# A change to a kernel

A Trainium2 kernel in Tile for eight cores. Each change is traced through the code before it is run; then its result is given, and at the end why.

## The inputs

From the reference program:

~~~python
kernel_name = 'mk_conv_preact_d2_conv_nhwc512_r2_6c1608'
~~~

The reference program's inputs, by name, type and shape, before any split over the cores:

~~~text
x: bfloat16 [8, 32, 32, 256]
L0_conv_qkv_w: bfloat16 [768, 256]
L0_conv_qkv_b: bfloat16 [768]
L0_conv_bias_table: bfloat16 [225, 16]
L1_conv_W: bfloat16 [256, 256]
L1_conv_b: bfloat16 [256]
~~~

## The kernel

This version passes the check below.

~~~python
import numpy as np
import ml_dtypes
from concourse import mybir
import concourse.bass as bass
from concourse.replica_groups import get_cc_xor_peer_info
ALU = mybir.AluOpType
ACT = mybir.ActivationFunctionType
BF = mybir.dt.bfloat16
F32 = mybir.dt.float32
GROUP = [list(range(8))]
def input_shard_spec():
    return {"x": (None, ("core_a", "core_b"), "hbm", None)}
def _consts():
    perm = np.zeros((128, 128), np.float32)
    for w in range(2):
        for ri in range(8):
            for ci in range(8):
                perm[ri * 16 + w * 8 + ci, w * 64 + ri * 8 + ci] = 1.0
    ident = np.eye(128, dtype=np.float32)
    ones = np.ones((128, 128), np.float32)
    row0 = np.zeros((128, 128), np.float32)
    row0[0] = 1.0
    sel = np.zeros((128, 128), np.float32)
    for j in range(64):
        for w in range(2):
            sel[(7 - j // 8) * 15 + 7 - j % 8, w * 64 + j] = 1.0
    bfc = np.concatenate([ident, perm, ones, row0, sel], axis=1).astype(ml_dtypes.bfloat16)
    gm = np.kron(np.eye(16), np.full((8, 8), 1.0 / 8192.0)).astype(np.float32)
    half = (np.arange(128) % 32 < 16).astype(np.float32)
    f = np.zeros((128, 132), np.float32)
    f[:, :128] = gm
    f[:, 128] = half
    f[:, 129] = 1.0 - half
    f[:, 130] = 1e-5
    mask = np.zeros((8, 128, 64), np.float32)
    for core in range(8):
        for w in range(2):
            wr, wc = core // 2, 2 * (core % 2) + w
            reg = np.zeros((8, 8))
            if wr == 3:
                reg[4:, :] += 2
            if wc == 3:
                reg[:, 4:] += 1
            reg = reg.reshape(64)
            mask[core, w * 64:(w + 1) * 64] = -100.0 * (reg[:, None] != reg[None, :])
    return bfc, f, mask.astype(ml_dtypes.bfloat16)
def kernel(tc, ins, outs):
    nc = tc.nc
    out = outs[0]
    x = ins["x"]
    qkv_w, qkv_b = ins["L0_conv_qkv_w"], ins["L0_conv_qkv_b"]
    btab, lw, lb = ins["L0_conv_bias_table"], ins["L1_conv_W"], ins["L1_conv_b"]
    bfc_np, fc_np, mask_np = _consts()
    bfc_d = nc.inline_tensor(bfc_np, name="c_bf")
    fc_d = nc.inline_tensor(fc_np, name="c_f32")
    mask_d = nc.inline_tensor(mask_np, name="c_mask")
    db = [nc.dram_tensor(f"db{t}", [32, 32, 256], BF) for t in range(8)]
    pid = nc.sync.partition_id()
    with (
        tc.sbuf_pool(name="const", bufs=1) as cp,
        tc.sbuf_pool(name="work", bufs=2) as wp,
        tc.psum_pool(name="spsum", bufs=1) as sp,
        tc.psum_pool(name="wpsum", bufs=4) as pp,
    ):
        nc.scalar.preload_act_table_set("natural_log_exp_and_others")
        xs = cp.tile([128, 8, 256], BF, name="xs")
        xr = x.rearrange("t ri ci c -> (ri ci) t c")
        nc.sync.dma_start(out=xs[:, 0:4, :], in_=xr[:, 0:4, :])
        nc.scalar.dma_start(out=xs[:, 4:8, :], in_=xr[:, 4:8, :])
        bfc = cp.tile([128, 640], BF, name="bfc")
        nc.sync.dma_start(out=bfc[:], in_=bfc_d[:])
        fc = cp.tile([128, 132], F32, name="fc")
        nc.scalar.dma_start(out=fc[:], in_=fc_d[:])
        wraw = cp.tile([128, 6, 256], BF, name="wraw")
        nc.sync.dma_start(out=wraw[:], in_=qkv_w.rearrange("(a p) c -> p a c", p=128))
        bg = cp.tile([113, 1024], BF, name="bg")
        bsrc = btab[:, :].tensor
        for lo, n in ((0, 112), (112, 1)):
            nc.gpsimd.dma_start(
                out=bg[lo:lo + n, :].rearrange("p (a b) -> p a b", a=8),
                in_=bass.AP(tensor=bsrc, offset=lo * 16, ap=[[16, n], [240, 8], [1, 128]]))
        mk = cp.tile([128, 64], BF, name="mk")
        nc.sync.dma_start(out=mk[:], in_=mask_d[bass.ds(pid, 1)].rearrange("a p f -> (a p) f"))
        lraw = cp.tile([128, 2, 256], BF, name="lraw")
        nc.scalar.dma_start(out=lraw[:], in_=lw.rearrange("(a p) c -> p a c", p=128))
        qb = cp.tile([128, 2], BF, name="qb")
        with nc.allow_non_contiguous_dma(reason="256 bias values"):
            nc.sync.dma_start(out=qb[:], in_=qkv_b[0:256].rearrange("(a p) -> p a", p=128))
        vb = cp.tile([128, 256], BF, name="vb")
        nc.scalar.dma_start(out=vb[:], in_=bass.AP(tensor=qkv_b[:].tensor, offset=512, ap=[[0, 128], [1, 256]]))
        lbr = cp.tile([128, 256], BF, name="lbr")
        nc.sync.dma_start(out=lbr[:], in_=bass.AP(tensor=lb[:].tensor, offset=0, ap=[[0, 128], [1, 256]]))
        ident, perm = bfc[:, 0:128], bfc[:, 128:256]
        ones_c, row0 = bfc[:, 256:257], bfc[:, 384:512]
        gm, m_e, m_o, eps = fc[:, 0:128], fc[:, 128:129], fc[:, 129:130], fc[:, 130:131]
        vx = [cp.tile([128, 16, 17], BF, name=f"vx{i}") for i in range(4)]
        for v in vx:
            nc.gpsimd.memset(v[:], 1.0)
        xp = cp.tile([128, 8, 256], BF, name="xp")
        x1 = cp.tile([128, 8, 256], BF, name="x1")
        wT = cp.tile([128, 2, 768], BF, name="wT")
        lT = cp.tile([128, 2, 256], BF, name="lT")
        bm = cp.tile([128, 4, 256], BF, name="bm")
        rz = cp.tile([128, 8, 16], F32, name="rz")
        gat1 = cp.tile([128, 8, 32], F32, name="gat1")
        gat2 = [cp.tile([128, 8, 8], F32, name=f"gat2_{p}") for p in range(4)]
        def bank(name, dt=F32):
            return pp.tile([128, 512 if dt == F32 else 1024], dt, name=name, tag="wk")
        def rstd_chain(name, src, n, r, nmr):
            s = wp.tile([128, 2, n], F32, name=name + "s")
            nc.vector.tensor_copy(s[:], src)
            v = wp.tile([128, n], F32, name=name + "v")
            nc.vector.tensor_tensor(out=v[:], in0=s[:, 0, :], in1=s[:, 0, :], op=ALU.mult)
            nc.vector.tensor_tensor(out=v[:], in0=s[:, 1, :], in1=v[:], op=ALU.subtract)
            nc.scalar.activation(out=v[:], in_=v[:], func=ACT.Ln, bias=eps)
            nc.scalar.activation(out=r, in_=v[:], func=ACT.Exp, scale=-0.5)
            nc.vector.scalar_tensor_tensor(out=nmr, in0=s[:, 0, :], scalar=-1.0, in1=r, op0=ALU.mult, op1=ALU.mult)
        with tc.collective(
            replica_groups=GROUP,
            shared_outs=[d[:] for d in db] + [gat1[:]] + [g[:] for g in gat2],
            sems=13,
        ) as cc:
            sq = cp.tile([128, 8, 256], BF, name="sq")
            nc.vector.tensor_tensor(out=sq[:, 0:4, :], in0=xs[:, 0:4, :], in1=xs[:, 0:4, :], op=ALU.mult)
            nc.vector.tensor_tensor(out=sq[:, 4:8, :], in0=xs[:, 4:8, :], in1=xs[:, 4:8, :], op=ALU.mult)
            ps = bank("stat1")
            for t in range(8):
                for k, s in enumerate((xs, sq)):
                    for hf in range(2):
                        col = k * 16 + hf * 8 + t
                        nc.tensor.matmul(ps[:, col:col + 1], lhsT=s[:, t, hf * 128:(hf + 1) * 128], rhs=ones_c, start=True, stop=True)
            st1 = cp.tile([128, 32], F32, name="st1")
            nc.vector.tensor_copy(st1[:], ps[:, 0:32])
            inc = cc.remote_dma_broadcast_einops(gat1[:], st1[:], remote_sem=cc.sems[0], repeat="R p f -> S p R f")
            cc.wait_inc(cc.sems[0], inc, acquire=[gat1[:]])
            for hf in range(2):
                ps = bank("wtp", BF)
                for a in range(6):
                    nc.tensor.transpose(ps[:, a * 128:(a + 1) * 128], wraw[:, a, hf * 128:(hf + 1) * 128], ident)
                nc.vector.tensor_scalar(out=wT[:, hf, 0:256], in0=ps[:, 0:256], scalar1=0.25, scalar2=None, op0=ALU.mult)
                nc.scalar.copy(wT[:, hf, 256:768], ps[:, 256:768])
            ps = bank("ltp", BF)
            for hf in range(2):
                for a in range(2):
                    nc.tensor.transpose(ps[:, hf * 256 + a * 128:hf * 256 + (a + 1) * 128], lraw[:, a, hf * 128:(hf + 1) * 128], ident)
            nc.scalar.copy(lT[:], ps[:, 0:512].rearrange("p (a b) -> p a b", a=2))
            qs = cp.tile([128, 2], F32, name="qs")
            nc.vector.tensor_scalar(out=qs[:], in0=qb[:], scalar1=0.25, scalar2=None, op0=ALU.mult)
            for ib in range(2):
                ps = bank("bsel")
                nc.tensor.matmul(ps[:], lhsT=bfc[0:113, 512:640], rhs=bg[:, ib * 512:(ib + 1) * 512], start=True, stop=True)
                bgv = ps[:].rearrange("p (i tt g eo) -> p g tt eo i", tt=2, g=4, eo=2)
                bmv = bm[:].rearrange("p g (tt eo i) -> p g tt eo i", tt=2, eo=2)
                for g in range(4):
                    for tt in range(2):
                        nc.vector.tensor_tensor(
                            out=bmv[:, g, tt, :, ib * 32:(ib + 1) * 32], in0=bgv[:, g, tt],
                            in1=mk[:, None, ib * 32:(ib + 1) * 32].to_broadcast([128, 2, 32]), op=ALU.add)
            for p in range(4):
                ps = bank("xpp")
                nc.tensor.matmul(ps[:], lhsT=perm, rhs=xs[:, 2 * p:2 * p + 2, :].rearrange("p a b -> p (a b)"), start=True, stop=True)
                nc.scalar.copy(xp[:, 2 * p:2 * p + 2, :], ps[:].rearrange("p (a b) -> p a b", a=2))
            ps = bank("g1")
            for r in range(8):
                nc.tensor.matmul(ps[:, 0:32], lhsT=gm, rhs=gat1[:, r, :], start=(r == 0), stop=(r == 7))
            r1 = cp.tile([128, 16], F32, name="r1")
            n1 = cp.tile([128, 16], F32, name="n1")
            rstd_chain("c1", ps[:, 0:32].rearrange("p (k f) -> p k f", k=2), 16, r1[:], n1[:])
            vstate = None
            for p in range(4):
                ps = bank("xT", BF)
                for im in range(2):
                    for hf in range(2):
                        j = hf * 2 + im
                        nc.tensor.transpose(ps[:, j * 128:(j + 1) * 128], xs[:, 2 * p + im, hf * 128:(hf + 1) * 128], perm)
                xn = wp.tile([128, 2, 256], BF, name="xn")
                for im in range(2):
                    for hf in range(2):
                        j, c = hf * 2 + im, hf * 8 + 2 * p + im
                        nc.scalar.activation(out=xn[:, hf, im * 128:(im + 1) * 128], in_=ps[:, j * 128:(j + 1) * 128], func=ACT.Identity, scale=r1[:, c:c + 1], bias=n1[:, c:c + 1])
                psq, psk, psv = bank("q"), bank("k"), bank("v")
                for dst, base in ((psq, 0), (psk, 256)):
                    for tt in range(2):
                        for hf in range(2):
                            nc.tensor.matmul(dst[:, tt * 256:(tt + 1) * 256], lhsT=wT[:, hf, base + tt * 128:base + (tt + 1) * 128], rhs=xn[:, hf, :], start=(hf == 0), stop=(hf == 1))
                for im in range(2):
                    for hf in range(2):
                        nc.tensor.matmul(psv[:, im * 256:(im + 1) * 256], lhsT=xn[:, hf, im * 128:(im + 1) * 128], rhs=wT[:, hf, 512:768], start=(hf == 0), stop=(hf == 1))
                q = wp.tile([128, 2, 256], BF, name="q")
                nc.vector.tensor_tensor(out=q[:], in0=psq[:].rearrange("p (a b) -> p a b", a=2), in1=qs[:, :, None].to_broadcast([128, 2, 256]), op=ALU.add)
                keo = wp.tile([128, 2, 512], BF, name="keo")
                for eo, m in enumerate((m_e, m_o)):
                    nc.scalar.activation(out=keo[:, eo, :], in_=psk[:], func=ACT.Copy, scale=m)
                vt = [vx[(2 * p + im) % 4] for im in range(2)]
                for im in range(2):
                    nc.vector.tensor_tensor(out=vt[im][:, :, 0:16], in0=psv[:, im * 256:(im + 1) * 256].rearrange("p (h d) -> p h d", h=16), in1=vb[:].rearrange("p (h d) -> p h d", h=16), op=ALU.add)
                sb = [sp.tile([128, 2, 4, 64], F32, name=f"sb{g}") for g in range(4)]
                at = [wp.tile([128, 2, 4, 64], BF, name=f"at{g}") for g in range(4)]
                for g in range(4):
                    nc.tensor.matmul(sb[g][:].rearrange("p a b c -> p a (b c)"), lhsT=ident, rhs=bm[:, g, None, :].to_broadcast([128, 2, 256]), start=True, stop=False, skip_group_check=True)
                for im in range(2):
                    for tt in range(2):
                        for eo in range(2):
                            for w in range(2):
                                for g in range(4):
                                    o = tt * 256 + im * 128 + w * 64
                                    nc.tensor.matmul(
                                        sb[g][w * 64:(w + 1) * 64, im, tt * 2 + eo, :],
                                        lhsT=keo[g * 32:(g + 1) * 32, eo, o:o + 64],
                                        rhs=q[g * 32:(g + 1) * 32, tt, im * 128 + w * 64:im * 128 + w * 64 + 64],
                                        start=False, stop=True, skip_group_check=True)
                for g in range(4):
                    nc.scalar.activation(out=at[g][:], in_=sb[g][:], func=ACT.Exp)
                av = [bank("av0"), bank("av1")]
                for ph in range(2):
                    for g in range(4):
                        for tt in range(2):
                            for eo in range(2):
                                h = tt * 8 + g * 2 + eo
                                for im in range(2):
                                    w = ph ^ im
                                    nc.tensor.matmul(
                                        av[im][w * 64:(w + 1) * 64, h * 17:h * 17 + 17],
                                        lhsT=at[g][w * 64:(w + 1) * 64, im, tt * 2 + eo, :],
                                        rhs=vt[im][w * 64:(w + 1) * 64, h, :], start=True, stop=True)
                y = wp.tile([128, 2, 256], BF, name="y")
                for im in range(2):
                    a3 = av[im][:, 0:272].rearrange("p (h d) -> p h d", h=16)
                    nc.vector.reciprocal(rz[:, 2 * p + im, :], a3[:, :, 16])
                    nc.vector.tensor_tensor(out=y[:, im, :].rearrange("p (h d) -> p h d", h=16), in0=a3[:, :, 0:16], in1=rz[:, 2 * p + im, :, None].to_broadcast([128, 16, 16]), op=ALU.mult)
                x1p = x1[:, 2 * p:2 * p + 2, :]
                nc.vector.tensor_tensor(out=x1p, in0=y[:], in1=xp[:, 2 * p:2 * p + 2, :], op=ALU.add)
                sq1 = wp.tile([128, 2, 256], BF, name="sq1")
                nc.gpsimd.tensor_tensor(out=sq1[:], in0=x1p, in1=x1p, op=ALU.mult)
                ps = bank("stat2")
                for im in range(2):
                    for hf in range(2):
                        for k in range(2):
                            s = x1[:, 2 * p + im, hf * 128:(hf + 1) * 128] if k == 0 else sq1[:, im, hf * 128:(hf + 1) * 128]
                            col = k * 4 + hf * 2 + im
                            nc.tensor.matmul(ps[:, col:col + 1], lhsT=s, rhs=ones_c, start=True, stop=True)
                st2 = wp.tile([128, 8], F32, name="st2")
                nc.vector.tensor_copy(st2[:], ps[:, 0:8])
                inc = cc.remote_dma_broadcast_einops(gat2[p][:], st2[:], remote_sem=cc.sems[1 + p], repeat="R p f -> S p R f")
                cc.wait_inc(cc.sems[1 + p], inc, acquire=[gat2[p][:]])
                psx = bank("x1T", BF)
                for im in range(2):
                    for hf in range(2):
                        j = hf * 2 + im
                        nc.tensor.transpose(psx[:, j * 128:(j + 1) * 128], x1[:, 2 * p + im, hf * 128:(hf + 1) * 128], ident)
                ps = bank("g2")
                for r in range(8):
                    nc.tensor.matmul(ps[:, 0:8], lhsT=gm, rhs=gat2[p][:, r, :], start=(r == 0), stop=(r == 7))
                r2 = wp.tile([128, 4], F32, name="r2")
                n2 = wp.tile([128, 4], F32, name="n2")
                rstd_chain("c2", ps[:, 0:8].rearrange("p (k f) -> p k f", k=2), 4, r2[:], n2[:])
                x1n = wp.tile([128, 2, 256], BF, name="x1n")
                for im in range(2):
                    for hf in range(2):
                        j = hf * 2 + im
                        nc.scalar.activation(out=x1n[:, hf, im * 128:(im + 1) * 128], in_=psx[:, j * 128:(j + 1) * 128], func=ACT.Identity, scale=r2[:, j:j + 1], bias=n2[:, j:j + 1])
                psh = bank("h")
                for im in range(2):
                    t = 2 * p + im
                    h = psh[:, im * 256:(im + 1) * 256]
                    nc.tensor.matmul(h, lhsT=row0, rhs=lbr[:], start=True, stop=False)
                    for hf in range(2):
                        nc.tensor.matmul(h, lhsT=x1n[:, hf, im * 128:(im + 1) * 128], rhs=lT[:, hf, :], start=False, stop=(hf == 1))
                    ut = wp.tile([128, 256], F32, name="u")
                    u = ut[:]
                    if t == 0:
                        nc.vector.tensor_copy(u, h)
                    else:
                        nc.vector.scalar_tensor_tensor(out=u, in0=vstate[:], scalar=0.5, in1=h, op0=ALU.mult, op1=ALU.add)
                    o = wp.tile([128, 256], BF, name="o")
                    if t < 7:
                        vstate = wp.tile([128, 256], F32, name="vs")
                        nc.vector.scalar_tensor_tensor(out=vstate[:], in0=u, scalar=2.0, in1=u, op0=ALU.is_lt, op1=ALU.mult)
                    nc.vector.scalar_tensor_tensor(out=o[:], in0=u, scalar=2.0, in1=x1[:, t, :], op0=ALU.is_ge, op1=ALU.add)
                    for arm in tc.SwitchCoreId(engines=[mybir.EngineType.Pool], n=128):
                        r = arm.logical % 8
                        pe = get_cc_xor_peer_info(arm.logical, r)
                        dst = db[t].rearrange("(wr ri) (b w ci) c -> wr b w ri ci c", wr=4, b=2, w=2)[r // 2][r % 2]
                        cc.remote_dma(dst, o[:], remote_sem=cc.sems[5 + t], pid=pe.peer_pid, routing_id=pe.peer_routing_id, dma_engine_mask=pe.peer_dma_mask)
                        if r == 0:
                            n = sum(bin(get_cc_xor_peer_info(arm.logical + k, k).peer_dma_mask).count("1") for k in range(8))
                            cc.wait_inc(cc.sems[5 + t], n, acquire=[db[t][:]])
                    nc.sync.dma_start(
                        out=out[t].rearrange("h w c -> (h w c)").rearrange("(a b) -> a b", a=64),
                        in_=db[t].rearrange("h w c -> (h w c)").rearrange("(a b) -> a b", a=64), cond=(pid == 0))
~~~

## The check

Each version is built for the chip and then run in the instruction-level simulator with its race detector on. The run must end, and the outputs must be finite and agree with the reference within bounds. A version can fail by a data race, a semaphore race, a deadlock, NaN or inf, wrong values, a read of memory that it has not written, or a refusal by the build. The simulator fills memory that was never written with NaN and refuses most reads of bytes that still belong to an earlier tile. Tile gives a tile its slot at its first write; tiles of one tag take their slots in the order in which the code first writes them, while other ready work may be reordered; a deadlock over slots is found when the kernel is built.

## Change 1, to the kernel above

~~~diff
--- before.py
+++ after.py
@@ -2,6 +2,7 @@
 import ml_dtypes
 from concourse import mybir
 import concourse.bass as bass
+from concourse.masks import make_identity
 from concourse.replica_groups import get_cc_xor_peer_info
 ALU = mybir.AluOpType
 ACT = mybir.ActivationFunctionType
@@ -9,22 +10,12 @@
 F32 = mybir.dt.float32
 GROUP = [list(range(8))]
 def input_shard_spec():
-    return {"x": (None, ("core_a", "core_b"), "hbm", None)}
+    return {"x": (None, "hbm", ("core_a", "core_b"), None)}
 def _consts():
-    perm = np.zeros((128, 128), np.float32)
-    for w in range(2):
-        for ri in range(8):
-            for ci in range(8):
-                perm[ri * 16 + w * 8 + ci, w * 64 + ri * 8 + ci] = 1.0
-    ident = np.eye(128, dtype=np.float32)
-    ones = np.ones((128, 128), np.float32)
-    row0 = np.zeros((128, 128), np.float32)
-    row0[0] = 1.0
     sel = np.zeros((128, 128), np.float32)
     for j in range(64):
         for w in range(2):
             sel[(7 - j // 8) * 15 + 7 - j % 8, w * 64 + j] = 1.0
-    bfc = np.concatenate([ident, perm, ones, row0, sel], axis=1).astype(ml_dtypes.bfloat16)
     gm = np.kron(np.eye(16), np.full((8, 8), 1.0 / 8192.0)).astype(np.float32)
     half = (np.arange(128) % 32 < 16).astype(np.float32)
     f = np.zeros((128, 132), np.float32)
@@ -35,7 +26,7 @@
     mask = np.zeros((8, 128, 64), np.float32)
     for core in range(8):
         for w in range(2):
-            wr, wc = core // 2, 2 * (core % 2) + w
+            wr, wc = 2 * (core % 2) + w, core // 2
             reg = np.zeros((8, 8))
             if wr == 3:
                 reg[4:, :] += 2
@@ -43,161 +34,186 @@
                 reg[:, 4:] += 1
             reg = reg.reshape(64)
             mask[core, w * 64:(w + 1) * 64] = -100.0 * (reg[:, None] != reg[None, :])
-    return bfc, f, mask.astype(ml_dtypes.bfloat16)
+    return sel.astype(ml_dtypes.bfloat16), f, mask.astype(ml_dtypes.bfloat16)
 def kernel(tc, ins, outs):
     nc = tc.nc
     out = outs[0]
     x = ins["x"]
     qkv_w, qkv_b = ins["L0_conv_qkv_w"], ins["L0_conv_qkv_b"]
     btab, lw, lb = ins["L0_conv_bias_table"], ins["L1_conv_W"], ins["L1_conv_b"]
-    bfc_np, fc_np, mask_np = _consts()
-    bfc_d = nc.inline_tensor(bfc_np, name="c_bf")
+    sel_np, fc_np, mask_np = _consts()
+    sel_d = nc.inline_tensor(sel_np, name="c_sel")
     fc_d = nc.inline_tensor(fc_np, name="c_f32")
     mask_d = nc.inline_tensor(mask_np, name="c_mask")
-    db = [nc.dram_tensor(f"db{t}", [32, 32, 256], BF) for t in range(8)]
+    units = [(0, 2), (2, 2), (4, 2), (6, 1), (7, 1)]
+    db = [nc.dram_tensor(f"db{u}", [n, 32, 32, 256], BF) for u, (_, n) in enumerate(units)]
     pid = nc.sync.partition_id()
     with (
         tc.sbuf_pool(name="const", bufs=1) as cp,
         tc.sbuf_pool(name="work", bufs=2) as wp,
         tc.psum_pool(name="spsum", bufs=1) as sp,
-        tc.psum_pool(name="wpsum", bufs=4) as pp,
+        tc.psum_pool(name="wpsum", bufs=3) as pp,
     ):
         nc.scalar.preload_act_table_set("natural_log_exp_and_others")
         xs = cp.tile([128, 8, 256], BF, name="xs")
-        xr = x.rearrange("t ri ci c -> (ri ci) t c")
+        xr = x.rearrange("t r c d -> (r c) t d")
         nc.sync.dma_start(out=xs[:, 0:4, :], in_=xr[:, 0:4, :])
         nc.scalar.dma_start(out=xs[:, 4:8, :], in_=xr[:, 4:8, :])
-        bfc = cp.tile([128, 640], BF, name="bfc")
-        nc.sync.dma_start(out=bfc[:], in_=bfc_d[:])
+        wraw = cp.tile([128, 6, 256], BF, name="wraw")
+        nc.sync.dma_start(out=wraw[:], in_=qkv_w.rearrange("(a p) c -> p a c", p=128))
         fc = cp.tile([128, 132], F32, name="fc")
         nc.scalar.dma_start(out=fc[:], in_=fc_d[:])
-        wraw = cp.tile([128, 6, 256], BF, name="wraw")
-        nc.sync.dma_start(out=wraw[:], in_=qkv_w.rearrange("(a p) c -> p a c", p=128))
+        ident = cp.tile([128, 128], BF, name="ident")
+        make_identity(nc, ident[:])
+        ones_t = cp.tile([128, 1], BF, name="ones_t")
+        nc.gpsimd.memset(ones_t[:], 1.0)
         bg = cp.tile([113, 1024], BF, name="bg")
         bsrc = btab[:, :].tensor
         for lo, n in ((0, 112), (112, 1)):
             nc.gpsimd.dma_start(
                 out=bg[lo:lo + n, :].rearrange("p (a b) -> p a b", a=8),
                 in_=bass.AP(tensor=bsrc, offset=lo * 16, ap=[[16, n], [240, 8], [1, 128]]))
+        sel = cp.tile([128, 128], BF, name="sel")
+        nc.scalar.dma_start(out=sel[:], in_=sel_d[:])
         mk = cp.tile([128, 64], BF, name="mk")
         nc.sync.dma_start(out=mk[:], in_=mask_d[bass.ds(pid, 1)].rearrange("a p f -> (a p) f"))
-        lraw = cp.tile([128, 2, 256], BF, name="lraw")
-        nc.scalar.dma_start(out=lraw[:], in_=lw.rearrange("(a p) c -> p a c", p=128))
-        qb = cp.tile([128, 2], BF, name="qb")
-        with nc.allow_non_contiguous_dma(reason="256 bias values"):
-            nc.sync.dma_start(out=qb[:], in_=qkv_b[0:256].rearrange("(a p) -> p a", p=128))
+        qb = cp.tile([1, 256], BF, name="qb")
+        nc.scalar.dma_start(
+            out=qb[:].rearrange("p (tt g e) -> (p tt) g e", tt=2, g=4),
+            in_=bass.AP(tensor=qkv_b[:].tensor, offset=0, ap=[[32, 2], [64, 4], [1, 32]]))
         vb = cp.tile([128, 256], BF, name="vb")
         nc.scalar.dma_start(out=vb[:], in_=bass.AP(tensor=qkv_b[:].tensor, offset=512, ap=[[0, 128], [1, 256]]))
-        lbr = cp.tile([128, 256], BF, name="lbr")
-        nc.sync.dma_start(out=lbr[:], in_=bass.AP(tensor=lb[:].tensor, offset=0, ap=[[0, 128], [1, 256]]))
-        ident, perm = bfc[:, 0:128], bfc[:, 128:256]
-        ones_c, row0 = bfc[:, 256:257], bfc[:, 384:512]
+        lraw = cp.tile([128, 2, 256], BF, name="lraw")
+        nc.sync.dma_start(out=lraw[:], in_=lw.rearrange("(a p) c -> p a c", p=128))
+        lbr = cp.tile([1, 256], BF, name="lbr")
+        nc.sync.dma_start(out=lbr[:], in_=bass.AP(tensor=lb[:].tensor, offset=0, ap=[[0, 1], [1, 256]]))
+        onesr = cp.tile([1, 128], BF, name="onesr")
+        nc.gpsimd.memset(onesr[:], 1.0)
         gm, m_e, m_o, eps = fc[:, 0:128], fc[:, 128:129], fc[:, 129:130], fc[:, 130:131]
-        vx = [cp.tile([128, 16, 17], BF, name=f"vx{i}") for i in range(4)]
+        vx = [cp.tile([128, 2, 16, 17], BF, name=f"vx{i}") for i in range(2)]
         for v in vx:
             nc.gpsimd.memset(v[:], 1.0)
-        xp = cp.tile([128, 8, 256], BF, name="xp")
         x1 = cp.tile([128, 8, 256], BF, name="x1")
+        xT = cp.tile([128, 2, 8, 128], BF, name="xT")
         wT = cp.tile([128, 2, 768], BF, name="wT")
         lT = cp.tile([128, 2, 256], BF, name="lT")
-        bm = cp.tile([128, 4, 256], BF, name="bm")
+        bm = cp.tile([128, 16, 64], BF, name="bm")
         rz = cp.tile([128, 8, 16], F32, name="rz")
         gat1 = cp.tile([128, 8, 32], F32, name="gat1")
         gat2 = [cp.tile([128, 8, 8], F32, name=f"gat2_{p}") for p in range(4)]
+        misc = sp.tile([128, 512], F32, name="misc")
         def bank(name, dt=F32):
             return pp.tile([128, 512 if dt == F32 else 1024], dt, name=name, tag="wk")
-        def rstd_chain(name, src, n, r, nmr):
-            s = wp.tile([128, 2, n], F32, name=name + "s")
-            nc.vector.tensor_copy(s[:], src)
-            v = wp.tile([128, n], F32, name=name + "v")
-            nc.vector.tensor_tensor(out=v[:], in0=s[:, 0, :], in1=s[:, 0, :], op=ALU.mult)
-            nc.vector.tensor_tensor(out=v[:], in0=s[:, 1, :], in1=v[:], op=ALU.subtract)
+        def group_stats(name, gat, n, ps, r, nmr):
+            s = wp.tile([128, n], F32, name=name + "s")
+            nc.vector.tensor_reduce(out=s[:], in_=gat[:].rearrange("p r f -> p f r"), axis=mybir.AxisListType.X, op=ALU.add)
+            nc.tensor.matmul(ps, lhsT=gm, rhs=s[:], start=True, stop=True)
+            n2 = n // 2
+            m = wp.tile([128, n2], F32, name=name + "m")
+            nc.vector.tensor_copy(m[:], ps[:, 0:n2])
+            v = wp.tile([128, n2], F32, name=name + "v")
+            nc.vector.tensor_tensor(out=v[:], in0=m[:], in1=m[:], op=ALU.mult)
+            nc.vector.tensor_tensor(out=v[:], in0=ps[:, n2:n], in1=v[:], op=ALU.subtract)
             nc.scalar.activation(out=v[:], in_=v[:], func=ACT.Ln, bias=eps)
             nc.scalar.activation(out=r, in_=v[:], func=ACT.Exp, scale=-0.5)
-            nc.vector.scalar_tensor_tensor(out=nmr, in0=s[:, 0, :], scalar=-1.0, in1=r, op0=ALU.mult, op1=ALU.mult)
+            nc.vector.scalar_tensor_tensor(out=nmr, in0=m[:], scalar=-1.0, in1=r, op0=ALU.mult, op1=ALU.mult)
+        st = {}
         with tc.collective(
             replica_groups=GROUP,
             shared_outs=[d[:] for d in db] + [gat1[:]] + [g[:] for g in gat2],
-            sems=13,
-        ) as cc:
+            sems=10,
+        ) as cc, tc.manual_schedule():
             sq = cp.tile([128, 8, 256], BF, name="sq")
+            xw = sp.tile([128, 4096], BF, name="xw", tag="sb")
             nc.vector.tensor_tensor(out=sq[:, 0:4, :], in0=xs[:, 0:4, :], in1=xs[:, 0:4, :], op=ALU.mult)
-            nc.vector.tensor_tensor(out=sq[:, 4:8, :], in0=xs[:, 4:8, :], in1=xs[:, 4:8, :], op=ALU.mult)
-            ps = bank("stat1")
-            for t in range(8):
-                for k, s in enumerate((xs, sq)):
+            nc.vector.tensor_tensor(out=sq[:, 4:6, :], in0=xs[:, 4:6, :], in1=xs[:, 4:6, :], op=ALU.mult)
+            nc.scalar.activation(out=sq[:, 6:8, :], in_=xs[:, 6:8, :], func=ACT.Square)
+            def stat1(s, k, ts):
+                for t in ts:
                     for hf in range(2):
                         col = k * 16 + hf * 8 + t
-                        nc.tensor.matmul(ps[:, col:col + 1], lhsT=s[:, t, hf * 128:(hf + 1) * 128], rhs=ones_c, start=True, stop=True)
+                        nc.tensor.matmul(misc[:, col:col + 1], lhsT=s[:, t, hf * 128:(hf + 1) * 128], rhs=ones_t[:], start=True, stop=True)
+            def xtr(ts):
+                for hf in range(2):
+                    for t in ts:
+                        j = hf * 8 + t
+                        nc.tensor.transpose(xw[:, j * 128:(j + 1) * 128], xs[:, t, hf * 128:(hf + 1) * 128], ident[:])
+            stat1(xs, 0, range(4))
+            xtr(range(4))
+            stat1(sq, 1, range(4))
+            stat1(xs, 0, range(4, 8))
+            stat1(sq, 1, range(4, 8))
             st1 = cp.tile([128, 32], F32, name="st1")
-            nc.vector.tensor_copy(st1[:], ps[:, 0:32])
+            nc.vector.tensor_copy(st1[:], misc[:, 0:32])
             inc = cc.remote_dma_broadcast_einops(gat1[:], st1[:], remote_sem=cc.sems[0], repeat="R p f -> S p R f")
             cc.wait_inc(cc.sems[0], inc, acquire=[gat1[:]])
+            xtr(range(4, 8))
+            xwv = xw[:, 0:2048].rearrange("p (a t k) -> p a t k", a=2, t=8)
             for hf in range(2):
-                ps = bank("wtp", BF)
                 for a in range(6):
-                    nc.tensor.transpose(ps[:, a * 128:(a + 1) * 128], wraw[:, a, hf * 128:(hf + 1) * 128], ident)
-                nc.vector.tensor_scalar(out=wT[:, hf, 0:256], in0=ps[:, 0:256], scalar1=0.25, scalar2=None, op0=ALU.mult)
-                nc.scalar.copy(wT[:, hf, 256:768], ps[:, 256:768])
-            ps = bank("ltp", BF)
+                    c0 = 2048 + hf * 1024 + (a // 2) * 256
+                    if a < 4:
+                        dst = xw[:, c0:c0 + 256].rearrange("p (tt g e) -> p g tt e", tt=2, g=4)[:, 2 * (a % 2):2 * (a % 2) + 2]
+                        src_id = ident[:].rearrange("p (g tt e) -> p g tt e", g=2, tt=2)
+                    else:
+                        dst = xw[:, c0 + (a % 2) * 128:c0 + (a % 2) * 128 + 128]
+                        src_id = ident[:]
+                    nc.tensor.transpose(dst, wraw[:, a, hf * 128:(hf + 1) * 128], src_id)
+            nc.scalar.copy(xT[:, 0], xwv[:, 0])
+            nc.vector.tensor_copy(xT[:, 1], xwv[:, 1])
             for hf in range(2):
-                for a in range(2):
-                    nc.tensor.transpose(ps[:, hf * 256 + a * 128:hf * 256 + (a + 1) * 128], lraw[:, a, hf * 128:(hf + 1) * 128], ident)
-            nc.scalar.copy(lT[:], ps[:, 0:512].rearrange("p (a b) -> p a b", a=2))
-            qs = cp.tile([128, 2], F32, name="qs")
-            nc.vector.tensor_scalar(out=qs[:], in0=qb[:], scalar1=0.25, scalar2=None, op0=ALU.mult)
-            for ib in range(2):
-                ps = bank("bsel")
-                nc.tensor.matmul(ps[:], lhsT=bfc[0:113, 512:640], rhs=bg[:, ib * 512:(ib + 1) * 512], start=True, stop=True)
-                bgv = ps[:].rearrange("p (i tt g eo) -> p g tt eo i", tt=2, g=4, eo=2)
-                bmv = bm[:].rearrange("p g (tt eo i) -> p g tt eo i", tt=2, eo=2)
-                for g in range(4):
-                    for tt in range(2):
-                        nc.vector.tensor_tensor(
-                            out=bmv[:, g, tt, :, ib * 32:(ib + 1) * 32], in0=bgv[:, g, tt],
-                            in1=mk[:, None, ib * 32:(ib + 1) * 32].to_broadcast([128, 2, 32]), op=ALU.add)
-            for p in range(4):
-                ps = bank("xpp")
-                nc.tensor.matmul(ps[:], lhsT=perm, rhs=xs[:, 2 * p:2 * p + 2, :].rearrange("p a b -> p (a b)"), start=True, stop=True)
-                nc.scalar.copy(xp[:, 2 * p:2 * p + 2, :], ps[:].rearrange("p (a b) -> p a b", a=2))
-            ps = bank("g1")
-            for r in range(8):
-                nc.tensor.matmul(ps[:, 0:32], lhsT=gm, rhs=gat1[:, r, :], start=(r == 0), stop=(r == 7))
+                c0 = 2048 + hf * 1024
+                nc.vector.tensor_scalar(out=wT[:, hf, 0:256], in0=xw[:, c0:c0 + 256], scalar1=0.25, scalar2=None, op0=ALU.mult)
+                nc.scalar.copy(wT[:, hf, 256:768], xw[:, c0 + 256:c0 + 768])
             r1 = cp.tile([128, 16], F32, name="r1")
             n1 = cp.tile([128, 16], F32, name="n1")
-            rstd_chain("c1", ps[:, 0:32].rearrange("p (k f) -> p k f", k=2), 16, r1[:], n1[:])
-            vstate = None
-            for p in range(4):
-                ps = bank("xT", BF)
-                for im in range(2):
-                    for hf in range(2):
-                        j = hf * 2 + im
-                        nc.tensor.transpose(ps[:, j * 128:(j + 1) * 128], xs[:, 2 * p + im, hf * 128:(hf + 1) * 128], perm)
+            group_stats("c1", gat1, 32, misc[:, 32:64], r1[:], n1[:])
+            qs = cp.tile([128, 2], F32, name="qs")
+            def xn_stage(p, engs):
                 xn = wp.tile([128, 2, 256], BF, name="xn")
-                for im in range(2):
-                    for hf in range(2):
-                        j, c = hf * 2 + im, hf * 8 + 2 * p + im
-                        nc.scalar.activation(out=xn[:, hf, im * 128:(im + 1) * 128], in_=ps[:, j * 128:(j + 1) * 128], func=ACT.Identity, scale=r1[:, c:c + 1], bias=n1[:, c:c + 1])
-                psq, psk, psv = bank("q"), bank("k"), bank("v")
-                for dst, base in ((psq, 0), (psk, 256)):
+                st[p, "xn"] = xn
+                for k, (hf, im) in enumerate(((0, 0), (1, 0), (0, 1), (1, 1))):
+                    c = hf * 8 + 2 * p + im
+                    o, i = xn[:, hf, im * 128:(im + 1) * 128], xT[:, hf, 2 * p + im, :]
+                    if engs[k] == "A":
+                        nc.scalar.activation(out=o, in_=i, func=ACT.Identity, scale=r1[:, c:c + 1], bias=n1[:, c:c + 1])
+                    else:
+                        e = nc.gpsimd if engs[k] == "P" else nc.vector
+                        e.tensor_scalar(out=o, in0=i, scalar1=r1[:, c:c + 1], scalar2=n1[:, c:c + 1], op0=ALU.mult, op1=ALU.add)
+            def proj(p):
+                xn = st[p, "xn"]
+                psk, psq, psv = bank("k"), bank("q"), bank("v")
+                st[p, "qkv"] = (psq, psk, psv)
+                for dst, base in ((psk, 256), (psq, 0)):
                     for tt in range(2):
                         for hf in range(2):
-                            nc.tensor.matmul(dst[:, tt * 256:(tt + 1) * 256], lhsT=wT[:, hf, base + tt * 128:base + (tt + 1) * 128], rhs=xn[:, hf, :], start=(hf == 0), stop=(hf == 1))
+                            w = wT[:, hf, base + tt * 128:base + (tt + 1) * 128]
+                            nc.tensor.matmul(dst[:, tt * 256:(tt + 1) * 256], lhsT=w, rhs=xn[:, hf, :], start=(hf == 0), stop=(hf == 1))
                 for im in range(2):
                     for hf in range(2):
                         nc.tensor.matmul(psv[:, im * 256:(im + 1) * 256], lhsT=xn[:, hf, im * 128:(im + 1) * 128], rhs=wT[:, hf, 512:768], start=(hf == 0), stop=(hf == 1))
+            def evac_k(p):
+                keo = wp.tile([128, 2, 512], BF, name="keo")
+                st[p, "keo"] = keo
+                for eo, m in enumerate((m_e, m_o)):
+                    nc.scalar.activation(out=keo[:, eo, :], in_=st[p, "qkv"][1][:], func=ACT.Copy, scale=m)
+            def evac_qv(p):
+                psq, _, psv = st[p, "qkv"]
                 q = wp.tile([128, 2, 256], BF, name="q")
+                st[p, "q"] = q
                 nc.vector.tensor_tensor(out=q[:], in0=psq[:].rearrange("p (a b) -> p a b", a=2), in1=qs[:, :, None].to_broadcast([128, 2, 256]), op=ALU.add)
-                keo = wp.tile([128, 2, 512], BF, name="keo")
-                for eo, m in enumerate((m_e, m_o)):
-                    nc.scalar.activation(out=keo[:, eo, :], in_=psk[:], func=ACT.Copy, scale=m)
-                vt = [vx[(2 * p + im) % 4] for im in range(2)]
-                for im in range(2):
-                    nc.vector.tensor_tensor(out=vt[im][:, :, 0:16], in0=psv[:, im * 256:(im + 1) * 256].rearrange("p (h d) -> p h d", h=16), in1=vb[:].rearrange("p (h d) -> p h d", h=16), op=ALU.add)
-                sb = [sp.tile([128, 2, 4, 64], F32, name=f"sb{g}") for g in range(4)]
-                at = [wp.tile([128, 2, 4, 64], BF, name=f"at{g}") for g in range(4)]
+                nc.vector.tensor_tensor(
+                    out=vx[p % 2][:, :, :, 0:16], in0=psv[:].rearrange("p (a h d) -> p a h d", a=2, h=16),
+                    in1=vb[:].rearrange("p (h d) -> p h d", h=16)[:, None].to_broadcast([128, 2, 16, 16]), op=ALU.add)
+            def scores(p):
+                sb = sp.tile([128, 4, 2, 4, 64], F32, name="sb", tag="sb")
+                st[p, "sb"] = sb
+                keo, q = st[p, "keo"], st[p, "q"]
                 for g in range(4):
-                    nc.tensor.matmul(sb[g][:].rearrange("p a b c -> p a (b c)"), lhsT=ident, rhs=bm[:, g, None, :].to_broadcast([128, 2, 256]), start=True, stop=False, skip_group_check=True)
+                    nc.tensor.matmul(
+                        sb[:, g].rearrange("p a b c -> p a (b c)"), lhsT=ident[:],
+                        rhs=bm[:, g * 4:(g + 1) * 4, :].rearrange("p h i -> p (h i)")[:, None, :].to_broadcast([128, 2, 256]),
+                        start=True, stop=False, skip_group_check=True)
                 for im in range(2):
                     for tt in range(2):
                         for eo in range(2):
@@ -205,86 +221,156 @@
                                 for g in range(4):
                                     o = tt * 256 + im * 128 + w * 64
                                     nc.tensor.matmul(
-                                        sb[g][w * 64:(w + 1) * 64, im, tt * 2 + eo, :],
+                                        sb[w * 64:(w + 1) * 64, g, im, tt * 2 + eo, :],
                                         lhsT=keo[g * 32:(g + 1) * 32, eo, o:o + 64],
                                         rhs=q[g * 32:(g + 1) * 32, tt, im * 128 + w * 64:im * 128 + w * 64 + 64],
                                         start=False, stop=True, skip_group_check=True)
-                for g in range(4):
-                    nc.scalar.activation(out=at[g][:], in_=sb[g][:], func=ACT.Exp)
-                av = [bank("av0"), bank("av1")]
-                for ph in range(2):
-                    for g in range(4):
-                        for tt in range(2):
-                            for eo in range(2):
-                                h = tt * 8 + g * 2 + eo
-                                for im in range(2):
-                                    w = ph ^ im
-                                    nc.tensor.matmul(
-                                        av[im][w * 64:(w + 1) * 64, h * 17:h * 17 + 17],
-                                        lhsT=at[g][w * 64:(w + 1) * 64, im, tt * 2 + eo, :],
-                                        rhs=vt[im][w * 64:(w + 1) * 64, h, :], start=True, stop=True)
-                y = wp.tile([128, 2, 256], BF, name="y")
-                for im in range(2):
-                    a3 = av[im][:, 0:272].rearrange("p (h d) -> p h d", h=16)
-                    nc.vector.reciprocal(rz[:, 2 * p + im, :], a3[:, :, 16])
-                    nc.vector.tensor_tensor(out=y[:, im, :].rearrange("p (h d) -> p h d", h=16), in0=a3[:, :, 0:16], in1=rz[:, 2 * p + im, :, None].to_broadcast([128, 16, 16]), op=ALU.mult)
+            def expo(p, im):
+                at = wp.tile([128, 4, 4, 64], BF, name=f"at{im}")
+                st[p, "at", im] = at
+                nc.scalar.activation(out=at[:], in_=st[p, "sb"][:, :, im], func=ACT.Exp)
+            def av_mm(p, im):
+                av = bank("av")
+                st[p, "av", im] = av
+                at = st[p, "at", im]
+                for h in range(16):
+                    for w in range(2):
+                        nc.tensor.matmul(
+                            av[w * 64:(w + 1) * 64, h * 17:h * 17 + 17],
+                            lhsT=at[w * 64:(w + 1) * 64, h // 4, h % 4, :],
+                            rhs=vx[p % 2][w * 64:(w + 1) * 64, im, h, :], start=True, stop=True)
+            def norm(p, im):
+                t = 2 * p + im
+                a3 = st[p, "av", im][:, 0:272].rearrange("p (h d) -> p h d", h=16)
+                y = wp.tile([128, 256], BF, name="y")
+                nc.vector.reciprocal(rz[:, t, :], a3[:, :, 16])
+                nc.vector.tensor_tensor(out=y[:].rearrange("p (h d) -> p h d", h=16), in0=a3[:, :, 0:16], in1=rz[:, t, :, None].to_broadcast([128, 16, 16]), op=ALU.mult)
+                nc.vector.tensor_tensor(out=x1[:, t, :], in0=y[:], in1=xs[:, t, :], op=ALU.add)
+            def squares(p, eng):
+                sq1 = wp.tile([128, 2, 256], BF, name="sq1")
+                st[p, "sq1"] = sq1
                 x1p = x1[:, 2 * p:2 * p + 2, :]
-                nc.vector.tensor_tensor(out=x1p, in0=y[:], in1=xp[:, 2 * p:2 * p + 2, :], op=ALU.add)
-                sq1 = wp.tile([128, 2, 256], BF, name="sq1")
-                nc.gpsimd.tensor_tensor(out=sq1[:], in0=x1p, in1=x1p, op=ALU.mult)
-                ps = bank("stat2")
-                for im in range(2):
-                    for hf in range(2):
-                        for k in range(2):
-                            s = x1[:, 2 * p + im, hf * 128:(hf + 1) * 128] if k == 0 else sq1[:, im, hf * 128:(hf + 1) * 128]
-                            col = k * 4 + hf * 2 + im
-                            nc.tensor.matmul(ps[:, col:col + 1], lhsT=s, rhs=ones_c, start=True, stop=True)
+                eng.tensor_tensor(out=sq1[:], in0=x1p, in1=x1p, op=ALU.mult)
+            def stats2(p):
+                for k in range(2):
+                    for im in range(2):
+                        for hf in range(2):
+                            s = x1[:, 2 * p + im] if k == 0 else st[p, "sq1"][:, im]
+                            c = 256 + k * 4 + hf * 2 + im
+                            nc.tensor.matmul(misc[:, c:c + 1], lhsT=s[:, hf * 128:(hf + 1) * 128], rhs=ones_t[:], start=True, stop=True)
                 st2 = wp.tile([128, 8], F32, name="st2")
-                nc.vector.tensor_copy(st2[:], ps[:, 0:8])
+                nc.vector.tensor_copy(st2[:], misc[:, 256:264])
                 inc = cc.remote_dma_broadcast_einops(gat2[p][:], st2[:], remote_sem=cc.sems[1 + p], repeat="R p f -> S p R f")
                 cc.wait_inc(cc.sems[1 + p], inc, acquire=[gat2[p][:]])
-                psx = bank("x1T", BF)
+            x1T = misc[:, 0:256].bitcast(BF)
+            def x1_tr(p):
                 for im in range(2):
                     for hf in range(2):
                         j = hf * 2 + im
-                        nc.tensor.transpose(psx[:, j * 128:(j + 1) * 128], x1[:, 2 * p + im, hf * 128:(hf + 1) * 128], ident)
-                ps = bank("g2")
-                for r in range(8):
-                    nc.tensor.matmul(ps[:, 0:8], lhsT=gm, rhs=gat2[p][:, r, :], start=(r == 0), stop=(r == 7))
+                        nc.tensor.transpose(x1T[:, j * 128:(j + 1) * 128], x1[:, 2 * p + im, hf * 128:(hf + 1) * 128], ident[:])
+            def gn2(p):
                 r2 = wp.tile([128, 4], F32, name="r2")
                 n2 = wp.tile([128, 4], F32, name="n2")
-                rstd_chain("c2", ps[:, 0:8].rearrange("p (k f) -> p k f", k=2), 4, r2[:], n2[:])
+                st[p, "gn2"] = (r2, n2)
+                group_stats("c2", gat2[p], 8, misc[:, 264:272], r2[:], n2[:])
+            def x1_norm(p, engs):
                 x1n = wp.tile([128, 2, 256], BF, name="x1n")
-                for im in range(2):
-                    for hf in range(2):
-                        j = hf * 2 + im
-                        nc.scalar.activation(out=x1n[:, hf, im * 128:(im + 1) * 128], in_=psx[:, j * 128:(j + 1) * 128], func=ACT.Identity, scale=r2[:, j:j + 1], bias=n2[:, j:j + 1])
+                st[p, "x1n"] = x1n
+                r2, n2 = st[p, "gn2"]
+                for k, (hf, im) in enumerate(((0, 0), (1, 0), (0, 1), (1, 1))):
+                    j = hf * 2 + im
+                    o, i = x1n[:, hf, im * 128:(im + 1) * 128], x1T[:, j * 128:(j + 1) * 128]
+                    if engs[k] == "A":
+                        nc.scalar.activation(out=o, in_=i, func=ACT.Identity, scale=r2[:, j:j + 1], bias=n2[:, j:j + 1])
+                    else:
+                        nc.vector.tensor_scalar(out=o, in0=i, scalar1=r2[:, j:j + 1], scalar2=n2[:, j:j + 1], op0=ALU.mult, op1=ALU.add)
+            def linear(p):
+                x1n = st[p, "x1n"]
                 psh = bank("h")
-                for im in range(2):
-                    t = 2 * p + im
+                st[p, "h"] = psh
+                for im in range(2):
                     h = psh[:, im * 256:(im + 1) * 256]
-                    nc.tensor.matmul(h, lhsT=row0, rhs=lbr[:], start=True, stop=False)
+                    nc.tensor.matmul(h, lhsT=onesr[:], rhs=lbr[:], start=True, stop=False)
                     for hf in range(2):
                         nc.tensor.matmul(h, lhsT=x1n[:, hf, im * 128:(im + 1) * 128], rhs=lT[:, hf, :], start=False, stop=(hf == 1))
-                    ut = wp.tile([128, 256], F32, name="u")
-                    u = ut[:]
+            def send(unit, o):
+                t0, n = units[unit]
+                for arm in tc.SwitchCoreId(engines=[mybir.EngineType.Pool], n=128):
+                    r = arm.logical % 8
+                    pe = get_cc_xor_peer_info(arm.logical, r)
+                    dst = db[unit][:, (r % 2) * 16:(r % 2) * 16 + 16, (r // 2) * 8:(r // 2) * 8 + 8, :].rearrange("n r c d -> r c n d")
+                    cc.remote_dma(dst, o[:], remote_sem=cc.sems[5 + unit], pid=pe.peer_pid, routing_id=pe.peer_routing_id, dma_engine_mask=pe.peer_dma_mask)
+                    if r == 0:
+                        k = sum(bin(get_cc_xor_peer_info(arm.logical + k, k).peer_dma_mask).count("1") for k in range(8))
+                        cc.wait_inc(cc.sems[5 + unit], k, acquire=[db[unit][:]])
+                nc.sync.dma_start(
+                    out=out[t0:t0 + n].rearrange("t h w c -> (t h w c)").rearrange("(a b) -> a b", a=64),
+                    in_=db[unit].rearrange("t h w c -> (t h w c)").rearrange("(a b) -> a b", a=64), cond=(pid == 0))
+            def lif(p):
+                o = wp.tile([128, 2, 256], BF, name="o")
+                st[p, "o"] = o
+                for im in range(2):
+                    t = 2 * p + im
+                    h = st[p, "h"][:, im * 256:(im + 1) * 256]
+                    u = wp.tile([128, 256], F32, name="u")
                     if t == 0:
-                        nc.vector.tensor_copy(u, h)
+                        nc.vector.tensor_copy(u[:], h)
                     else:
-                        nc.vector.scalar_tensor_tensor(out=u, in0=vstate[:], scalar=0.5, in1=h, op0=ALU.mult, op1=ALU.add)
-                    o = wp.tile([128, 256], BF, name="o")
+                        nc.vector.scalar_tensor_tensor(out=u[:], in0=st["v"][:], scalar=0.5, in1=h, op0=ALU.mult, op1=ALU.add)
                     if t < 7:
-                        vstate = wp.tile([128, 256], F32, name="vs")
-                        nc.vector.scalar_tensor_tensor(out=vstate[:], in0=u, scalar=2.0, in1=u, op0=ALU.is_lt, op1=ALU.mult)
-                    nc.vector.scalar_tensor_tensor(out=o[:], in0=u, scalar=2.0, in1=x1[:, t, :], op0=ALU.is_ge, op1=ALU.add)
-                    for arm in tc.SwitchCoreId(engines=[mybir.EngineType.Pool], n=128):
-                        r = arm.logical % 8
-                        pe = get_cc_xor_peer_info(arm.logical, r)
-                        dst = db[t].rearrange("(wr ri) (b w ci) c -> wr b w ri ci c", wr=4, b=2, w=2)[r // 2][r % 2]
-                        cc.remote_dma(dst, o[:], remote_sem=cc.sems[5 + t], pid=pe.peer_pid, routing_id=pe.peer_routing_id, dma_engine_mask=pe.peer_dma_mask)
-                        if r == 0:
-                            n = sum(bin(get_cc_xor_peer_info(arm.logical + k, k).peer_dma_mask).count("1") for k in range(8))
-                            cc.wait_inc(cc.sems[5 + t], n, acquire=[db[t][:]])
-                    nc.sync.dma_start(
-                        out=out[t].rearrange("h w c -> (h w c)").rearrange("(a b) -> a b", a=64),
-                        in_=db[t].rearrange("h w c -> (h w c)").rearrange("(a b) -> a b", a=64), cond=(pid == 0))
+                        v = wp.tile([128, 256], F32, name="vs")
+                        nc.vector.scalar_tensor_tensor(out=v[:], in0=u[:], scalar=2.0, in1=u[:], op0=ALU.is_lt, op1=ALU.mult)
+                        st["v"] = v
+                    nc.vector.scalar_tensor_tensor(out=o[:, im, :], in0=u[:], scalar=2.0, in1=x1[:, t, :], op0=ALU.is_ge, op1=ALU.add)
+                    if p == 3:
+                        send(3 + im, o[:, im, :])
+                if p < 3:
+                    send(p, o)
+            xn_stage(0, "ADAD")
+            ps = bank("ltp", BF)
+            for hf in range(2):
+                for a in range(2):
+                    nc.tensor.transpose(ps[:, hf * 256 + a * 128:hf * 256 + (a + 1) * 128], lraw[:, a, hf * 128:(hf + 1) * 128], ident[:])
+            nc.tensor.matmul(misc[:, 128:129], lhsT=qb[:, 0:128], rhs=onesr[:, 0:1], start=True, stop=True)
+            nc.tensor.matmul(misc[:, 129:130], lhsT=qb[:, 128:256], rhs=onesr[:, 0:1], start=True, stop=True)
+            nc.vector.tensor_scalar(out=qs[:], in0=misc[:, 128:130], scalar1=0.25, scalar2=None, op0=ALU.mult)
+            nc.scalar.copy(lT[:], ps[:, 0:512].rearrange("p (a b) -> p a b", a=2))
+            for ib in range(2):
+                ps = bank("bsel")
+                nc.tensor.matmul(ps[:], lhsT=sel[0:113, :], rhs=bg[:, ib * 512:(ib + 1) * 512], start=True, stop=True)
+                nc.vector.tensor_tensor(
+                    out=bm[:, :, ib * 32:(ib + 1) * 32].rearrange("p h i -> p i h"), in0=ps[:].rearrange("p (i h) -> p i h", h=16),
+                    in1=mk[:, ib * 32:(ib + 1) * 32, None].to_broadcast([128, 32, 16]), op=ALU.add)
+            proj(0)
+            evac_k(0)
+            evac_qv(0)
+            xn_stage(1, "PPPP")
+            for i in range(4):
+                scores(i)
+                expo(i, 0)
+                expo(i, 1)
+                if i < 3:
+                    proj(i + 1)
+                av_mm(i, 0)
+                if i < 3:
+                    evac_k(i + 1)
+                    evac_qv(i + 1)
+                if i > 0:
+                    gn2(i - 1)
+                norm(i, 0)
+                av_mm(i, 1)
+                norm(i, 1)
+                squares(i, nc.vector if i == 3 else nc.gpsimd)
+                if i > 0:
+                    x1_norm(i - 1, "AAAA")
+                    linear(i - 1)
+                stats2(i)
+                x1_tr(i)
+                if i > 0:
+                    lif(i - 1)
+                if i < 2:
+                    xn_stage(i + 2, "PPPP")
+            gn2(3)
+            x1_norm(3, "ADAD")
+            linear(3)
+            lif(3)
~~~

### Trace

1. The diff, in order:
   - Imports: `make_identity`.
   - Shard spec: rows by `hbm`, columns by `core_a, core_b`. `_consts` drops perm, ones and row0; the mask indices swap.
   - Units and DRAM: five units `(0,2),(2,2),(4,2),(6,1),(7,1)`, with `db` shaped `[n,32,32,256]`.
   - PSUM: `wpsum` goes to 3 buffers, and `misc` plus tag `sb` sit in `spsum`.
   - Loads: `ident`, `ones_t`, `onesr`, `sel`, a one-row `qb`, a one-row `lbr`.
   - `group_stats` replaces `rstd_chain`; 10 semaphores; `tc.manual_schedule()`.
   - Stage functions; head order g*4+tt*2+eo; the `av_mm` loop; the software pipeline.

2. Shard and windows. The old code used core//2 as the row block and core%2 as the column half. Now a core holds 16 rows by 8 columns, so partition = r*8+c = w*64+ri*8+ci. The window is then already contiguous, which is what perm used to produce. The mask uses `wr, wc = 2 * (core % 2) + w, core // 2`, and the send writes rows `(r % 2) * 16` and columns `(r // 2) * 8`. All three agree.

3. Send shapes. `dst` becomes [16,8,2,256] in order r c n d, and `o` is [128,2,256]. For p=3 they are [16,8,1,256] and [128,256]. Element order matches. The old call also paired a split DRAM view with a 128-partition tile.

4. PSUM space. `misc` is 2 KiB, one bank. `xw` is 4096*2 = 8 KiB and `sb` is 2048*4 = 8 KiB, sharing tag `sb`: four banks. `wk` takes three. The total is 8 of 8.

5. Strided transposes into `xw`. With hf=1, c0 starts at element 3072, byte 6144, which is bank 3. Each piece stays inside that bank. For a<4 the destination is [128,2,2,32] with inner runs of 32 bf16 elements, even and 4-byte aligned. The Trainium skill's PSUM page says each element then lands at its own address. Source column g'*64+tt*32+e goes to tt*128+(2*(a%2)+g')*32+e. So a channel is g*64+tt*32+e and its head is g*4+tt*2+eo.

6. Do all readers use that head order? `bm[:, g * 4:(g + 1) * 4, :]` and `sb` index tt*2+eo; `av_mm` reads `h // 4, h % 4`; v stays in natural order. The `qb` source `[[32, 2], [64, 4], [1, 32]]` has the same permutation. The order is consistent.

7. `qb` destination: `"p (tt g e) -> (p tt) g e"` on a one-partition tile. Merging p (count 1) with tt gives a leading dim of step 128, count 2, in a 256-element row. Is it an access to a second partition? Flat indexing keeps it at partition 0, elements 0 and 128. A reading that takes dim 0 strictly as partitions would not. The lowering of this view is not printed, so this stays a risk and not a finding.

8. Bias by matmul: `lhsT=qb[:, 0:128]` with `onesr[:, 0:1]` has K=1, M=128 and writes `misc[:, 128:129]`. `onesr` is memset beforehand. `qs` scales by 0.25 as before. The `onesr` by `lbr` product replaces row0 by `lbr`.

9. `misc` contents. stat1 uses columns 0:32, gn1 32:64, the bias 128:130, x1T 0:256, stats2 256:264, gn2 264:272. Every matmul there is `start=True, stop=True`, so clearing the bank's bits loses no partial sum. x1T of step i-1 is read by `x1_norm(i - 1)` before `x1_tr(i)` overwrites it, and the old stats are gone by `x1_tr(0)`. Cross-engine access to the one tile is serialized by Tile.

10. Score accumulation. Each `sb[:, g]` is 512 fp32, one bank. The identity matmul starts all 512 columns in all quadrants, and the later `start=False` products add. Row tile g writes only bank g.

11. `av_mm` now alternates w inside one bank: rows 0-63 to partitions 0-63, then rows 64-127 to partitions 64-127. Is it a PSUM conflict between row tiles? The skill's PSUM page quotes AWS against different row tiles in one bank at once, yet measures that error for one bank × quadrant. Here the quadrants are 0-1 against 2-3, never shared. The earlier loop spread the pairs over two banks but also changed row tile within a bank at the `ph` switch with no wait. The risk is real but the quadrants are disjoint.

12. Slots of `wk`, three deep. The sequence is ltp, bsel, bsel, then k0, q0, v0. At i=0 `proj(1)` takes k1, q1, v1 after the evacuations of step 0. `av_mm(0, 0)` then needs a slot of k1, q1 or v1, released by `evac_k(1)` or `evac_qv(1)`, which stand later in the code. Is it a cycle? `evac_k(1)` runs on ScalarE behind `expo(0, 0)` and `expo(0, 1)`, and needs `proj(1)`, already ahead on TensorE. It waits on nothing after `av_mm`. The second av and h need slots too, and q1's and v1's are freed by `evac_qv` on VectorE ahead of the norms. At i=1, `proj(2)` needs slots freed by `norm(0, ·)` and by `evac_k(1)` or `evac_qv(1)`. At i=3 there is no proj. No engine-level cycle exists; only a strict global order would make one, and the printed lines do not state that.

13. `sb` slot: `xw` is read by the xT and wT copies before `scores(0)`; `scores(i+1)` waits for both `expo(i, ·)`. `at0` and `at1` have two buffers each.

14. Remote waits. Semaphore 0, then 1-4, then 5-9 make ten, each used once. Every core issues its broadcast before its own wait. If core 0's Pool waits for `db[i-1]`, the other cores need only `gat2[i-1]`, which core 0 sent already. No cross-core cycle appears.

15. Operands. GpSimd touches only xT, r1, n1, x1 and sq1, all SBUF. Each VectorE operation has at most one PSUM input: `group_stats` copies m to SBUF first. `group_stats` sums the eight ranks before gm, equal by linearity. Column c = hf*8+t matches st1, and j = hf*2+im matches st2.

16. LIF and output. `st["v"]` crosses from one t to the next, with two `vs` buffers. For p=3, `o[:, 0, :]` is sent before `o[:, 1, :]` is written; the regions are disjoint.

17. No certain fault was found. The riskiest new access is the `av` pair sharing a bank, closed by `av[w * 64:(w + 1) * 64, ...]` keeping quadrants apart. After it come the slot order around `evac_k(i + 1)` and the merged `qb` view. The forecast is a pass, with doubt from those three.

Verdict before the run: it passes the check (chance of passing: 64 in 100).

### Result

The version was refused by the build.

~~~text
ValueError: I-131: neuron-cc cannot compile the DMA traced at kernel.py:89. Its destination access pattern on qb_130 is [[128, 2], [32, 4], [1, 32]] ([step, count] in elements, after Bass reshaped it to match the other side), starting at element 0. Dim 0 has a step of 128, but dim 0 on SB visits partitions, which are 256 elements apart in this tensor. To stay inside one partition, make that partition dim 0 with a count of 1 and put the steps in later dims, for example tile[p : p + 1, :].rearrange("o (a b) -> o a b", b=...). To visit several partitions, step a multiple of 256 elements, or issue one DMA for each step of dim 0.
~~~

## Trying a fix

Step 7 left this open: the message's `[128, 2]` at dim 0 of `qb_130` is the merged `(p tt)`, read as partitions 256 elements apart. The repair must keep partition 0 as dim 0 with count 1; one DMA per `tt` does, and the one-row `lbr` load needs no change.

~~~diff
--- before.py
+++ after.py
@@ -79,7 +79,8 @@
         nc.sync.dma_start(out=mk[:], in_=mask_d[bass.ds(pid, 1)].rearrange("a p f -> (a p) f"))
         qb = cp.tile([1, 256], BF, name="qb")
-        nc.scalar.dma_start(
-            out=qb[:].rearrange("p (tt g e) -> (p tt) g e", tt=2, g=4),
-            in_=bass.AP(tensor=qkv_b[:].tensor, offset=0, ap=[[32, 2], [64, 4], [1, 32]]))
+        for tt in range(2):
+            nc.scalar.dma_start(
+                out=qb[:, tt * 128:(tt + 1) * 128].rearrange("p (g e) -> p g e", g=4),
+                in_=bass.AP(tensor=qkv_b[:].tensor, offset=tt * 32, ap=[[0, 1], [64, 4], [1, 32]]))
         vb = cp.tile([128, 256], BF, name="vb")
         nc.scalar.dma_start(out=vb[:], in_=bass.AP(tensor=qkv_b[:].tensor, offset=512, ap=[[0, 128], [1, 256]]))
~~~

Each DMA now has shape [1, 4, 32] on both sides, with only partition 0 in dim 0. Offsets 0 and 32 with step 64 read the same 256 values in the same order, and the tile's size is unchanged. The build stopped at this load, so later faults may be hidden. The main doubt is the three `wk` slots under `tc.manual_schedule()`, where `av_mm(0, 0)` stands before `evac_k(1)`. Chance of passing: 66 in 100.

The patched version passed the check.

The run confirms the diagnosis: with one DMA per `tt` the build accepts the `qb` load, and the simulated outputs agree with the reference; the patched version was not run on a chip. The patch cures the fault for the check. It gives up the single load, now two DMAs, and keeps the head order. The pass also settles, for this check, the forecast's doubt about the three `wk` slots.

## Why change 1 failed

The deciding rule is that an SBUF operand takes its partitions from dim 0 alone, and here dim 0 steps half a row. The Trainium skill's DMA page says that the DGE applies later steps inside the partition's row. Before the change `qb` was a `[128, 2]` tile loaded from `"(a p) -> p a"`, so its partition axis was never merged with a free axis.

On a chip. The build refuses this version, so no program exists and nothing reaches a chip.

The trace in hindsight. Step 7 stood on the very line. It computed "step 128, count 2, in a 256-element row" and then left it open as "a risk and not a finding", on the ground that the lowering of the view is not printed. No lowering was needed: the view string puts `(p tt)` in dim 0, and the DMA page states that dim 0 alone gives the partition. The flat reading, which keeps the access at partition 0, was left standing without support. Step 17 then ranked this view last among its three doubts and forecast a pass.

Step 14 spoke of core 0's Pool waiting for `db[i-1]`. `cc.wait_inc` by default executes nothing and holds no engine; later accesses to the acquired buffer wait, here the `nc.sync.dma_start` that reads `db[unit]`. The conclusion of no cycle there still stands.

Step 12 has a slip: no `h` is written at i=0; the first `h` comes at i=1. At i=1 `evac_k(2)` and `evac_qv(2)` free their slots ahead of the norms, so the step's conclusion is unchanged. The list in step 15 is also too short, since GpSimd also writes `xn`, `vx`, `ones_t` and `onesr`; all of these are in SBUF, so its point holds. The doubts of steps 11 and 12 concern lines that the patched version leaves unchanged, and it passed.

To carry over. When a change adds a DMA with a rearranged SBUF side, write out dim 0 of the view: where its count is above 1, give it a step of a whole number of partitions; a step inside the row from element 0, as here, the build refuses. Merging the partition axis with a free axis that is split into several parts, as `(p tt)` does, breaks this even on a one-partition tile.
